# A change to a kernel

A Trainium2 kernel in raw Bass. Each change is traced through the code before it is run; then its result is given, and at the end why.

## The inputs

From the reference program:

~~~python
kernel_name = 'mk_seq_preln_d1_jaxref_r8_59ac3a'
~~~

The reference program's inputs, by name, type and shape:

~~~text
L0_attn_x: float32 [4, 1024, 128]
L0_attn_mask: bool [4, 256]
L0_attn_W_qk: float32 [128, 1024]
L0_attn_W_v: float32 [128, 128]
L0_attn_W_out: float32 [128, 128]
L0_attn_b_out: float32 [128]
L0_attn_conv: float32 [8, 21]
L0_ffn_ew: float32 [6, 3]
L0_ffn_act_w: float32 [6]
L0_ffn_We: float32 [20, 128, 128]
L0_ffn_be: float32 [20, 128]
L0_ffn_Wq: float32 [6, 128, 128]
L0_ffn_Wk: float32 [6, 128, 128]
L0_ffn_Wv: float32 [6, 128, 128]
L0_ffn_Wo: float32 [6, 128, 128]
L0_ffn_ln_g: float32 [128]
L0_ffn_ln_b: float32 [128]
~~~

## The kernel

This version passes the check below. Parts that the changes do not touch are left out, as marked.

~~~python
from contextlib import ExitStack
import numpy as np
import concourse.bass as bass
from concourse import mybir
F32 = mybir.dt.float32
F32R = mybir.dt.float32r
BF16 = mybir.dt.bfloat16
ACT = mybir.ActivationFunctionType
ALU = mybir.AluOpType
AX = mybir.AxisListType
P = 128
BATCH, TOK, DIM = 4, 1024, 128
HEADS, QUAD, DV = 8, 4, 16
SLOT = 32
CHUNK = 512
NCHUNK = TOK // CHUNK
KB = TOK // P
BPC = CHUNK // P
DQK = 64
MAXPOS = 10
NREL = 2 * MAXPOS + 1
SCALE_A = DQK ** -0.5
KROWS_A = 96
MROW_A = DQK
WIN = 2 * P + MAXPOS
EPS_X = 1e-5
EPS_G = 1e-6
NE = 512
HALF_STEPS = NCHUNK * KB
PIECES = QUAD * KB
NODES = 6
UNITS = NODES * BATCH
SCALE_B = DV ** -0.5
TERMS = ((0, 0), (0, 1), (1, 0), (1, 1), (0, 2), (2, 0))
MROW_B = DV * len(TERMS)
KROWS_B = MROW_B + 3
UNIT_STEPS = 2 * HALF_STEPS
PAIRS = (UNITS - 4) // 2
WP_COLS = 2 * P + 2
WF_COLS = 2 * P + 1
D16 = 16
def edges():
    at, out = 0, []
    for c in range(NODES):
        n = min(c + 1, 5)
        out.append((at + n - 1, at, at + n // 2))
        at += n
    return out
def side(kb, qc):
    r = kb - BPC * qc
    if r in (0, 1):
        return 0, 0, P * (r + 1) + MAXPOS, P - P * r
    if r in (2, 3):
        return 1, P * r - MAXPOS, CHUNK, 0
    if r == BPC:
        return 1, CHUNK - MAXPOS, CHUNK, 0
    if r == -1:
        return 0, 0, MAXPOS, 2 * P
    return (0 if r < 0 else 1), 0, 0, 0
def chain(eng, sem, base):
    n = [0]
    def link(ins):
        n[0] += 1
        ins.then_inc(sem, 1)
        eng.wait_ge(sem, base + n[0])
    return link
def program(nc, x, w_qk, w_v, w_out, b_out, conv, conv_rev, ew, act_w, We, be, Wq, Wk, Wv, Wo, ln_g, ln_b,
            ident, exchange, out):
    def dram(name, shape):
        return nc.dram_tensor(name, shape, F32, kind="Internal").ap()
# ... lines 71 to 77 left out
    partd = nc.dram_tensor("partd", [P, 2, 3, TOK], BF16, kind="Internal").ap()
    x_rows = x.rearrange("b (t p) d -> b p t d", p=P)
    out_rows = out.rearrange("b (t p) d -> b p t d", p=P)
    with ExitStack() as ctx:
        def psum(name, n):
            return ctx.enter_context(nc.psum_tensor(name, [P, n], F32))
# ... lines 84 to 87 left out
        sid = ctx.enter_context(nc.sbuf_tensor("ident_sb", [P, P], F32))
        stored = ctx.enter_context(nc.semaphore("node_stored"))
        with nc.sbuf_tensor("tab_scores", [P, 2, HEADS, WIN], F32) as tabS, \
                nc.sbuf_tensor("tab_maxima", [P, 2, HEADS, WIN], F32R) as tabM:
# ... lines 92 to 97 left out
def allocators(nc, ctx):
    def sb(name, shape, dt=F32):
        return ctx.enter_context(nc.sbuf_tensor(name, shape, dt))
    def sem(name):
        return ctx.enter_context(nc.semaphore(name))
    return sb, sem
def prelude(nc, psM, psS, psX, sid, exchange, x_rows, conv, conv_rev, ew, act_w, We, be, Wq, Wk, Wv, Wo, ident,
            xnt, ext, wpd, wvd, wfd, tabS, tabM):
    EDGES, EDGE = edges(), We.shape[0]
# ... lines 107 to 145 left out
        def table(n):
            return tabS[:, n // HEADS, n % HEADS] if n < 2 * HEADS else tabM[:, n // HEADS - 2, n % HEADS]
# ... lines 148 to 310 left out
def context_done(nc, dve, c32, den, inv, q, g, ring, o_copied, den_step, steady):
    copied, base = known(dve, g + 1), known(dve, 3 * g)
    dve.wait_ge(steady, 1)
    dve.wait_ge(o_copied, copied)
    link = chain(dve, den_step, base)
    link(nc.vector.transpose(den[:], c32[:, ring]))
    nc.vector.reciprocal(inv[:], den[:].rearrange("p (k r) -> p k r", r=SLOT)[:, :, DV * (1 - q)]).then_inc(den_step, 1)
def context_inverse(nc, dve, rec, inv, wide, q, g, cn_done, rec_ready, den_step, steady):
    there, spread = known(dve, 3 * g + 2), known(dve, 3 * g + 3)
    if not (isinstance(g, int) and g == 0):
        used = known(dve, g)
        dve.wait_ge(cn_done, used)
    dve.wait_ge(den_step, there)
    nc.vector.tensor_copy(wide[q][:, :, DV * q:DV * q + DV],
                          inv[:].unsqueeze(2).to_broadcast([P, CHUNK // SLOT, DV])).then_inc(den_step, 1)
    dve.wait_ge(steady, 1)
    dve.wait_ge(den_step, spread)
    nc.vector.transpose(rec[:], wide[q][:].rearrange("p k r -> p (k r)")).then_inc(rec_ready, 1)
def first_attention(nc, psM, psS, psO, psX, sid, x_rows, w_qk, w_v, w_out, b_out, conv, xnt, x1d, node, tabS, tabM,
                    stored):
    with ExitStack() as ctx:
# ... lines 332 to 377 left out
        PJ = 8
        PJ_ORDER = [(qk, j, c) for j in range(2) for qk in range(2) for c in range(NCHUNK)]
        TWICE_STEP = {2: 0, 3: 1, 5: 4, 6: 5}
        Q_PJ = [n for n in range(PJ) if not PJ_ORDER[n][0]]
        V_STEP, MT_STEP, FIRST_M, M_STEPS = 4, 15, 4, 11
        FO = {0: 5, 1: 11}
        FT = {0: 8, 1: 14}
        def pieces_at(s):
            first, last = (min(max(0, n), M_STEPS) for n in (s - FIRST_M, s - FIRST_M + 1))
            return range(PIECES * first // M_STEPS, PIECES * last // M_STEPS)
        def pj_bank(n):
            return psM[n % 4 // 2][:, CHUNK * (n % 2):CHUNK * (n % 2) + CHUNK]
        with nc.Block() as block:
# ... lines 391 to 403 left out
                def maxima(hh, q):
                    sp.wait_ge(mt_copied, hh + 1)
                    for k in range(2):
                        row = qlm[q][MROW_A + k:MROW_A + k + 1, :, :].bitcast(F32)
                        sp.dma_start(row.rearrange("o i (t n) -> o (i t) n", t=KB), mhl[:, k].bitcast(F32)).then_inc(mrow, D16)
                def x1_store(b, c):
                    f = NCHUNK * b + c
                    sp.wait_ge(x1_ready, f + 1)
                    sp.dma_start(x1d[one(f)].rearrange("o p t d -> (o p) t d"), x1[:]).then_inc(x1_out, D16)
                def node_store(b, c):
                    f = NCHUNK * b + c
                    sp.wait_ge(ft_copied, f + 1)
                    sp.dma_start(node[one(b), :, CHUNK * c:CHUNK * c + CHUNK].rearrange("o p n -> (o p) n"),
                                 nt[:]).then_inc(stored, D16)
                def load_rows(b, c):
                    f = NCHUNK * b + c
                    if not (isinstance(f, int) and f == 0):
                        sp.wait_ge(x1_out, f * D16)
                    sp.dma_start(x1[:], x_rows[one(b), :, BPC * c:BPC * c + BPC].rearrange("o p t d -> (o p) t d")
                                 ).then_inc(xr_in, D16)
# ... lines 424 to 449 left out
            def _(pe):
                def project(hh, q, n):
                    qk, j, c = PJ_ORDER[n]
                    if q == 0 and n == 0:
                        pe.wait_ge(xn_in, (hh // 2 + 1) * D16)
                    if n >= 4:
                        pe.wait_ge(pj_low, PJ * hh + n - 3)
                    elif n == 0 and not (isinstance(hh, int) and hh == 0):
                        pe.wait_ge(mx_done, PIECES * hh)
                    col = qk * HEADS * DQK + (QUAD * q + 2 * j) * DQK
                    pe.matmul(pj_bank(n), wqk[:, col:col + P], xnb[:, CHUNK * c:CHUNK * c + CHUNK],
                              start=True, stop=True).then_inc(pj_ready, 1)
                def values(hh, q):
                    for kb in range(KB):
                        ins = pe.matmul(psX[:, 64 * kb:64 * kb + 64], xnb[:, P * kb:P * kb + P],
                                        wv[:, 64 * q:64 * q + 64], start=True, stop=True)
                    ins.then_inc(v_ready, 1)
# ... lines 467 to 482 left out
                def turn_maxima(hh):
                    pe.wait_ge(mx_final, hh + 1)
                    pe.transpose(psX[0:PIECES, 0:P], mx[:], sid[:]).then_inc(mt_ready, 1)
# ... lines 486 to 503 left out
                def contexts(hh, q, s):
                    kb, g = s % KB, NCHUNK * hh + s // KB
                    if s == 0:
                        pe.wait_ge(v_copied, hh + 1)
                    pe.wait_ge(exp_done, QUAD * (HALF_STEPS * hh + s + 1))
                    if kb == 0 and not (isinstance(g, int) and g == 0):
                        pe.wait_ge(o_copied, g)
                    for i in range(QUAD):
                        ins = pe.matmul(psO[SLOT * i:SLOT * i + SLOT, :], vs[q][:, kb, i], pt[:, s % 2, i],
                                        start=kb == 0, stop=kb == KB - 1)
                    ins.then_inc(pv_done, 1)
                def output(b, c):
                    pe.wait_ge(cn_done, 2 * NCHUNK * b + NCHUNK + c + 1)
                    for t in range(BPC):
                        ins = pe.matmul(psX[:, P * t:P * t + P], cn[:, 1, c, P * t:P * t + P], wo[:],
                                        start=True, stop=True)
                    ins.then_inc(fo_ready, 1)
                def turn_rows(b, c):
                    pe.wait_ge(xh_ready, NCHUNK * b + c + 1)
                    for t in range(BPC):
                        ins = pe.transpose(psX[:, P * t:P * t + P], x1[:, t], sid[:])
                    ins.then_inc(ft_ready, 1)
                def half(hh, b, q, first, last):
                    for s in range(HALF_STEPS):
                        scores(hh, q, s, 0)
                        scores(hh, q, s, 1)
                        if not last:
                            for p in pieces_at(s)[:2]:
                                maxima(hh + 1, 1 - q, p)
                            if s < PJ // 2:
                                project(hh + 1, 1 - q, 2 * s)
                            if s == V_STEP:
                                pe.wait_ge(mt_copied, hh + 1)
                                values(hh + 1, 1 - q)
                            if s == MT_STEP:
                                if not (first and q == 0):
                                    pe.wait_ge(ft_copied, NCHUNK * b + q)
                                else:
                                    pe.wait_ge(v_copied, hh + 2)
                                turn_maxima(hh + 1)
                        if s == FO[q] and not (first and q == 0):
                            if last:
                                pe.wait_ge(mt_copied, hh + 1)
                            else:
                                pe.wait_ge(v_copied, hh + 2)
                            output(b - 1 + q, 1 - q)
                        if s == FT[q] and not (first and q == 0):
                            pe.wait_ge(fo_copied, NCHUNK * b + q)
                            turn_rows(b - 1 + q, 1 - q)
                        scores(hh, q, s, 2)
                        scores(hh, q, s, 3)
                        if not last and s < PJ // 2:
                            project(hh + 1, 1 - q, 2 * s + 1)
                        if s:
                            contexts(hh, q, s - 1)
                        elif not (first and q == 0):
                            contexts(hh - 1, 1 - q, HALF_STEPS - 1)
                        if not last:
                            for p in pieces_at(s)[2:]:
                                maxima(hh + 1, 1 - q, p)
# ... lines 564 to 586 left out
            def _(act):
                def high(hh, q, n):
                    qk, j, c = PJ_ORDER[n]
                    act.wait_ge(pj_ready, PJ * hh + n + 1)
                    for k in range(2):
                        ins = act.activation((qhh, khl)[qk][q][0:DQK, 2 * j + k, CHUNK * c:CHUNK * c + CHUNK],
                                             pj_bank(n)[DQK * k:DQK * k + DQK, :], ACT.Identity)
                    ins.then_inc(pj_high, 1)
                def twice(hh, q, n):
                    j, c = PJ_ORDER[n][1:]
                    heads, cols = slice(2 * j, 2 * j + 2), slice(CHUNK * c, CHUNK * c + CHUNK)
                    act.wait_ge(pj_high, PJ * hh + n + 1)
                    act.activation(qhh[q][DQK:P, heads, cols], qhh[q][0:DQK, heads, cols].bitcast(F32),
                                   ACT.Identity).then_inc(q_twice, 1)
                def values(hh, q):
                    act.wait_ge(v_ready, hh + 1)
                    act.activation(vs[q][:, :, :, DV * q:DV * q + DV], psX[:].rearrange("p (k i d) -> p k i d", k=KB, i=QUAD),
                                   ACT.Identity).then_inc(v_copied, 1)
                def root(b, c):
                    act.wait_ge(ve_ready, NCHUNK * b + c + 1)
                    act.activation(sd[:], mv[:, :, 1], ACT.Sqrt).then_inc(sd_ready, 1)
                def turned(b, c):
                    f = NCHUNK * b + c
                    act.wait_ge(ft_ready, f + 1)
                    if not (isinstance(f, int) and f == 0):
                        act.wait_ge(stored, f * D16)
                    act.activation(nt[:], psX[:], ACT.Identity).then_inc(ft_copied, 1)
                def context_copy(g, ring):
                    act.wait_ge(pv_done, KB * (g + 1))
                    if not (isinstance(g, int) and g < 2):
                        act.wait_ge(cn_done, g - 1)
                    act.activation(c32[:, ring], psO[:], ACT.Identity).then_inc(o_copied, 1)
                def half(hh, b, q, first, last):
                    begin = first and q == 0
                    for s in range(HALF_STEPS):
                        if s % KB == 1 and not (begin and s == 1):
                            context_copy(NCHUNK * hh + s // KB - 1, (s // KB + 1) % 2)
                        if not (begin and s < 2):
                            act.wait_ge(pv_done, HALF_STEPS * hh + s - 1)
                        at = (0, NREL - 1)[side(s % KB, s // KB)[0]]
                        for i in range(QUAD):
                            n = QUAD * s + i
                            act.wait_ge(s_ready, QUAD * HALF_STEPS * hh + n + 1)
                            act.activation(pt[:, s % 2, i], psS[n % 2][:], ACT.Exp, scale=SCALE_A,
                                           bias=cb[:, QUAD * q + i, at:at + 1]
                                           ).then_inc(exp_done, 1)
                            if i == 1:
                                if not last and s == V_STEP:
                                    values(hh + 1, 1 - q)
                                if s == FO[q] + 1 and not begin:
                                    root(b - 1 + q, 1 - q)
                                if s == FT[q] and not begin:
                                    turned(b - 1 + q, 1 - q)
                            if i == 0 and not last and s in TWICE_STEP:
                                twice(hh + 1, 1 - q, TWICE_STEP[s])
                            if i >= 2 and not last and s < PJ // 2:
                                high(hh + 1, 1 - q, 2 * s + i - 2)
                act.wait_ge(cb_in, D16)
                act.wait_ge(consts, 1)
                for n in range(PJ):
                    high(0, 0, n)
                for n in Q_PJ:
                    twice(0, 0, n)
                values(0, 0)
                half(0, 0, 0, True, False)
                half(1, 0, 1, True, False)
                with act.Fori(1, BATCH - 1) as b:
                    half(2 * b, b, 0, False, False)
                    half(2 * b + 1, b, 1, False, False)
                half(2 * BATCH - 2, BATCH - 1, 0, False, False)
                half(2 * BATCH - 1, BATCH - 1, 1, False, True)
                context_copy(2 * NCHUNK * BATCH - 1, 1)
                root(BATCH - 1, 1)
                turned(BATCH - 1, 1)
            @block.vector
            def _(dve):
                def low(hh, q, n):
                    qk, j, c = PJ_ORDER[n]
                    cols = slice(CHUNK * c, CHUNK * c + CHUNK)
                    dst = (qlm[q][0:DQK], khl[q][DQK:P])[qk]
                    dve.wait_ge(pj_high, PJ * hh + n + 1)
                    for k in range(2):
                        ins = nc.vector.tensor_tensor(dst[:, 2 * j + k, cols], pj_bank(n)[DQK * k:DQK * k + DQK, :],
                                                      (qhh, khl)[qk][q][0:DQK, 2 * j + k, cols].bitcast(F32),
                                                      ALU.subtract)
                    ins.then_inc(pj_low, 1)
                def maxima(hh, p):
                    dve.wait_ge(mx_ready, PIECES * hh + p + 1)
                    if p == 0 and not (isinstance(hh, int) and hh == 0):
                        dve.wait_ge(mx_final, hh)
                    nc.vector.tensor_reduce(mx2[:, p], psM[p % 2][:].rearrange("p (c n) -> p c n", c=NCHUNK), AX.X,
                                            ALU.max).then_inc(mx_done, 1)
                def maxima_final(hh, q):
                    dve.wait_ge(mx_done, PIECES * (hh + 1))
                    nc.vector.tensor_tensor(mx3[:], mx2[:], cm[:, QUAD * q:QUAD * q + QUAD].rearrange(
                        "p i t c -> p (i t) c"), ALU.add).then_inc(mx_biased, 1)
                    dve.wait_ge(mx_biased, hh + 1)
                    if not (isinstance(hh, int) and hh == 0):
                        dve.wait_ge(mt_ready, hh)
                    nc.vector.tensor_reduce(mx[:], mx3[:], AX.X, ALU.max).then_inc(mx_final, 1)
                def turned_maxima(hh):
                    dve.wait_ge(mt_ready, hh + 1)
                    if not (isinstance(hh, int) and hh == 0):
                        dve.wait_ge(mrow, 2 * hh * D16)
                    nc.vector.tensor_copy(mhl[:, 0], psX[0:PIECES, 0:P]).then_inc(mt_high, 1)
                    dve.wait_ge(mt_high, hh + 1)
                    nc.vector.tensor_tensor(mhl[:, 1], psX[0:PIECES, 0:P], mhl[:, 0].bitcast(F32),
                                            ALU.subtract).then_inc(mt_copied, 1)
# ... lines 695 to 713 left out
                def rows_norm(b, c):
                    f = NCHUNK * b + c
                    dve.wait_ge(sd_ready, f + 1)
                    nc.vector.reciprocal(rs[:], sd[:]).then_inc(rs_done, 1)
                    dve.wait_ge(rs_done, f + 1)
                    dve.wait_ge(x1_out, (f + 1) * D16)
                    for t in range(BPC):
                        ins = nc.vector.tensor_scalar(x1[:, t], x1[:, t], mv[:, t, 0:1], rs[:, t:t + 1],
                                                      ALU.subtract, ALU.mult)
                    ins.then_inc(xh_ready, 1)
                def half(hh, b, q, first, last):
                    begin = first and q == 0
                    for s in range(HALF_STEPS):
                        if not last:
                            for p in pieces_at(s)[:2]:
                                maxima(hh + 1, p)
                            if s < PJ // 2:
                                low(hh + 1, 1 - q, 2 * s)
                                low(hh + 1, 1 - q, 2 * s + 1)
                            if s == MT_STEP:
                                turned_maxima(hh + 1)
                        if s % KB == 1 and not (begin and s == 1):
                            context_done(nc, dve, c32, den, inv, q if s > KB else 1 - q, NCHUNK * hh + s // KB - 1, (s // KB + 1) % 2,
                                         o_copied, den_step, consts)
                        if s % KB == 2 and not (begin and s == 2):
                            context_inverse(nc, dve, rec, inv, wide, q if s > KB else 1 - q, NCHUNK * hh + s // KB - 1, cn_done,
                                            rec_ready, den_step, consts)
                        if s == FO[q] and not begin:
                            rows_out(b - 1 + q, 1 - q)
                        if s == FT[q] - 1 and not begin:
                            rows_norm(b - 1 + q, 1 - q)
                        if not last:
                            for p in pieces_at(s)[2:]:
                                maxima(hh + 1, p)
                            if s == MT_STEP - 1:
                                maxima_final(hh + 1, 1 - q)
# ... lines 750 to 777 left out
            def _(pool):
                def normalise(hh, q, c):
                    g = NCHUNK * hh + c
                    pool.wait_ge(rec_ready, g + 1)
                    if not (isinstance(hh, int) and hh < 2):
                        pool.wait_ge(fo_ready, hh - q - NCHUNK + c + 1)
                    if not q:
                        nc.gpsimd.tensor_tensor(cn[:, 0, c], c32[:, c], rec[:], ALU.mult).then_inc(cn_done, 1)
                        return
                    nc.gpsimd.tensor_tensor(cn[:, 1, c], c32[:, c], rec[:], ALU.mult).then_inc(cn_alone, 1)
                    pool.wait_ge(cn_alone, hh + c)
                    nc.gpsimd.tensor_tensor(cn[:, 1, c], cn[:, 1, c], cn[:, 0, c], ALU.add).then_inc(cn_done, 1)
                def again(hh, q, kb):
                    start = isinstance(hh, int) and hh == 0
                    if start and kb == 0:
                        pool.wait_ge(pj_high, PJ)
                    if not start:
                        used = known(pool, QUAD * (HALF_STEPS * (hh - 1) + KB + kb + 1))
                        pool.wait_ge(consts, 1)
                        pool.wait_ge(s_ready, used)
                    cols = slice(P * kb, P * kb + P)
                    nc.gpsimd.tensor_scalar(khm[0:DQK, :, cols], khl[q][0:DQK, :, cols].bitcast(F32), 0.0, None, ALU.add
                                            ).then_inc(k_again, 1)
                def half(hh, q, first, last):
                    if not (first and q == 0):
                        normalise(hh - 1, 1 - q, 1)
                    if not last:
                        for kb in range(2):
                            again(hh + 1, 1 - q, kb)
                    normalise(hh, q, 0)
                    if not last:
                        for kb in range(2, KB):
                            again(hh + 1, 1 - q, kb)
# ... lines 811 to 825 left out
def known(eng, value):
    return value if isinstance(value, int) else eng.snap(eng.to_reg(value))
def one(i):
    return slice(i, i + 1) if isinstance(i, int) else bass.ds(i, 1)
def graph(nc, psM, psS, psO, psX, sid, wpd, wvd, wfd, node, partd, stored):
    with ExitStack() as ctx:
# ... lines 832 to 849 left out
        ones = sem("b_ones")
        minus = sem("b_minus")
        p_in, v_in, f_in = sem("b_p_in"), sem("b_v_in"), sem("b_f_in")
        pj_ready, pj_copied, split_done, rest_done = (
            sem("b_pj_ready"), sem("b_pj_copied"), sem("b_split_done"), sem("b_rest_done"))
        spilled = sem("b_spilled")
        stacked = [sem("b_stacked0"), sem("b_stacked1")]
        v_ready, v_copied = sem("b_v_ready"), sem("b_v_copied")
        mx_ready, mx_done = sem("b_mx_ready"), sem("b_mx_done")
        mt_ready, mt_copied, mp_step, mp_done = sem("b_mt_ready"), sem("b_mt_copied"), sem("b_mp_step"), sem("b_mp_done")
        mrow = [sem("b_mrow0"), sem("b_mrow1")]
        s_ready, exp_done, pv_done = sem("b_s_ready"), sem("b_exp_done"), sem("b_pv_done")
        cn_alone = sem("b_cn_alone")
        o_copied, den_step, rec_ready, cn_done = sem("b_o_copied"), sem("b_den_step"), sem("b_rec_ready"), sem("b_cn_done")
        fin_ready, fin_copied = sem("b_fin_ready"), sem("b_fin_copied")
        PJ = 2 * NCHUNK
        NS = QUAD * UNIT_STEPS
        NM = 2 * PIECES
        NG = 2 * NCHUNK
        STACK = 2 * len(TERMS) * D16
        PER_STEP = NM // UNIT_STEPS
        PJ_STEP = {9: 0, 10: 1, 12: 2, 13: 3}
        V_STEP = {6: 0, 7: 1}
        MT1_STEP, FIN1_STEP, MT0_STEP, FIN0_STEP = 1, 4, 17, 28
        GROUP_STEP = {KB * g + 1: g for g in range(NG)}
        def is_first(u):
            return isinstance(u, int) and u == 0
        def split(eng, vec, w, n):
            qk, c = n // NCHUNK, n % NCHUNK
            cols = slice(CHUNK * c, CHUNK * c + CHUNK)
            eng.wait_ge(pj_copied, PJ * w + n + 1)
            if not (is_first(w) and n == 0):
                eng.wait_ge(split_done, PJ * w + n)
            vec.tensor_tensor(part[:, qk, 1, cols], full[:, qk, cols], part[:, qk, 0, cols], ALU.subtract)
            vec.tensor_tensor(rest[:], full[:, qk, cols], part[:, qk, 0, cols], ALU.subtract).then_inc(rest_done, 1)
            eng.wait_ge(rest_done, PJ * w + n + 1)
            vec.tensor_tensor(part[:, qk, 2, cols], rest[:], part[:, qk, 1, cols], ALU.subtract).then_inc(split_done, 1)
        with nc.Block() as block:
            @block.sync
            def _(sp):
                def row(t, i):
                    return t[one(i)].rearrange("o p n -> (o p) n")
                def at(value):
                    return known(sp, value)
                def load_projection(w):
                    used, there = at(PJ * w), at(NCHUNK * D16 * (w + 1))
                    c, query_at = at(w // BATCH), at(w)
                    key_at = at(w % BATCH + w // (5 * BATCH) * BATCH)
                    if not is_first(w):
                        sp.wait_ge(pj_copied, used)
                    sp.wait_ge(stored, there)
                    sp.dma_start(wp[:], row(wpd, c)).then_inc(p_in, D16)
                    sp.dma_start(xq[:], row(node, query_at)).then_inc(p_in, D16)
                    sp.dma_start(xk[:], row(node, key_at)).then_inc(p_in, D16)
                def load_values(w):
                    used, there = at(2 * w), at(NCHUNK * D16 * (w + 1))
                    c, value_at = at(w // BATCH), at((w // BATCH + 1) // 2 * BATCH + w % BATCH)
                    if not is_first(w):
                        sp.wait_ge(v_ready, used)
                    sp.wait_ge(stored, there)
                    sp.dma_start(wv[:], row(wvd, c)).then_inc(v_in, D16)
                    sp.dma_start(xv[:], row(node, value_at)).then_inc(v_in, D16)
                def load_residual(u):
                    used, c, query_at = at(NCHUNK * u), at(u // BATCH), at(u)
                    if not is_first(u):
                        sp.wait_ge(fin_copied, used)
                    sp.dma_start(wf[:], row(wfd, c)).then_inc(f_in, D16)
                    sp.dma_start(xf[:], row(node, query_at)).then_inc(f_in, D16)
                def spill(w):
                    sp.wait_ge(split_done, PJ * (w + 1))
                    sp.dma_start(partd, part[:]).then_inc(spilled, D16)
                def stack(w, par, q):
                    there = at(D16 * (w + 1))
                    free = at(NS * (w - 2) + NS // 2 * (q + 1))
                    if not (isinstance(w, int) and w < 2):
                        sp.wait_ge(s_ready, free)
                    sp.wait_ge(spilled, there)
                    for t, (a, b) in enumerate(TERMS):
                        for qk, dst, k in ((0, qs, a), (1, ks, b)):
                            src = partd[:, qk, k].rearrange("(h d) t -> d h t", d=DV)
                            sp.dma_start(dst[par][DV * t:DV * t + DV, QUAD * q:QUAD * q + QUAD, :],
                                         src[:, QUAD * q:QUAD * q + QUAD]).then_inc(stacked[q], D16)
                def maxima_rows(w, par, q):
                    sp.wait_ge(mp_done, 2 * w + q + 1)
                    for k in range(3):
                        dst = qs[par][MROW_B + k:MROW_B + k + 1, QUAD * q:QUAD * q + QUAD, :]
                        sp.dma_start(dst.rearrange("o i (t n) -> o (i t) n", t=KB), mpart[:, k]).then_inc(mrow[q], D16)
                def store(u, c):
                    ready, before = at(NCHUNK * u + c + 1), at(D16 * (NCHUNK * (u + BATCH) + c))
                    entry = at(u + BATCH)
                    sp.wait_ge(fin_copied, ready)
                    if not (is_first(u) and c == 0):
                        sp.wait_ge(stored, before)
                    sp.dma_start(node[one(entry), :, CHUNK * c:CHUNK * c + CHUNK].rearrange("o p n -> (o p) n"),
                                 nt[:, c]).then_inc(stored, D16)
                def unit(u, par, look):
                    if look >= 1:
                        stack(u + 1, 1 - par, 1)
                    if look >= 2:
                        load_projection(u + 2)
                    if look >= 1:
                        load_values(u + 1)
                    maxima_rows(u, par, 1)
                    if not is_first(u):
                        store(u - 1, 1)
                    load_residual(u)
                    if look >= 2:
                        spill(u + 2)
                        stack(u + 2, par, 0)
                    if look >= 1:
                        maxima_rows(u + 1, 1 - par, 0)
                    store(u, 0)
# ... lines 962 to 980 left out
            def _(pe):
                def project(w, n):
                    qk, c = n // NCHUNK, n % NCHUNK
                    if n == 0:
                        pe.wait_ge(p_in, 3 * D16 * (w + 1))
                    pe.matmul(psX[:], wp[:, P * qk:P * qk + P], (xq, xk)[qk][:, CHUNK * c:CHUNK * c + CHUNK],
                              start=True, stop=True).then_inc(pj_ready, 1)
                def values(w, n):
                    if n == 0:
                        pe.wait_ge(v_in, 2 * D16 * (w + 1))
                    for t in range(BPC):
                        kb = BPC * n + t
                        ins = pe.matmul(psX[:, P * t:P * t + P], xv[:, P * kb:P * kb + P], wv[:],
                                        start=True, stop=True)
                    ins.then_inc(v_ready, 1)
                def maxima(w, par, p):
                    h, qb = p // KB, p % KB
                    if p % PIECES == 0:
                        pe.wait_ge(stacked[p // PIECES], STACK * (w + 1))
                    if not (is_first(w) and p < 2):
                        pe.wait_ge(mx_done, NM * w + p - 1)
                    for kc in range(NCHUNK):
                        ins = pe.matmul(psM[p % 2][:, CHUNK * kc:CHUNK * kc + CHUNK],
                                        qs[par][0:MROW_B, h, P * qb:P * qb + P],
                                        ks[par][0:MROW_B, h, CHUNK * kc:CHUNK * kc + CHUNK], start=True, stop=True)
                    ins.then_inc(mx_ready, 1)
                def turn_maxima(w, q):
                    pe.wait_ge(mx_done, NM * w + PIECES * (q + 1))
                    pe.transpose(psX[0:PIECES, 0:P], mx[:, PIECES * q:PIECES * q + PIECES], sid[:]).then_inc(mt_ready, 1)
                def scores(u, par, s, i):
                    n = QUAD * s + i
                    if n % (NS // 2) == 0:
                        pe.wait_ge(mrow[s // HALF_STEPS], 3 * D16 * (u + 1))
                    if not (is_first(u) and n < 2):
                        pe.wait_ge(exp_done, NS * u + n - 1)
                    h, qc, kb = QUAD * (s // HALF_STEPS) + i, s // KB % NCHUNK, s % KB
                    pe.matmul(psS[n % 2][:], ks[par][0:KROWS_B, h, P * kb:P * kb + P],
                              qs[par][0:KROWS_B, h, CHUNK * qc:CHUNK * qc + CHUNK],
                              start=True, stop=True).then_inc(s_ready, 1)
                def contexts(u, par, s):
                    kb, g = s % KB, s // KB
                    if s == 0:
                        pe.wait_ge(v_copied, 2 * (u + 1))
                    pe.wait_ge(exp_done, NS * u + QUAD * (s + 1))
                    if kb == 0 and not (is_first(u) and g == 0):
                        pe.wait_ge(o_copied, NG * u + g)
                    for i in range(QUAD):
                        ins = pe.matmul(psO[SLOT * i:SLOT * i + SLOT, :], vs[par][:, kb, QUAD * (s // HALF_STEPS) + i],
                                        pt[:, s % 2, i], start=kb == 0, stop=kb == KB - 1)
                    ins.then_inc(pv_done, 1)
                def output(u, c):
                    pe.wait_ge(f_in, 2 * D16 * (u + 1))
                    pe.wait_ge(cn_done, NG * u + NCHUNK + c + 1)
                    pe.matmul(psX[:], wf[:, 0:P], xf[:, CHUNK * c:CHUNK * c + CHUNK], start=True, stop=False)
                    pe.matmul(psX[:], wf[:, P:2 * P], cn[:, 1, c], start=False, stop=True).then_inc(fin_ready, 1)
                def unit(u, par, look):
                    for s in range(UNIT_STEPS):
                        scores(u, par, s, 0)
                        scores(u, par, s, 1)
                        if look >= 1:
                            for p in range(PER_STEP * s, PER_STEP * (s + 1)):
                                maxima(u + 1, 1 - par, p)
                        if s == MT1_STEP:
                            if is_first(u):
                                pe.wait_ge(mt_copied, 1)
                            else:
                                pe.wait_ge(fin_copied, NCHUNK * u - 1)
                            turn_maxima(u, 1)
                        if s == FIN1_STEP and not is_first(u):
                            pe.wait_ge(mt_copied, 2 * (u + 1))
                            output(u - 1, 1)
                        if s in V_STEP and look >= 1:
                            if V_STEP[s]:
                                pe.wait_ge(v_copied, 2 * (u + 1) + 1)
                            elif is_first(u):
                                pe.wait_ge(mt_copied, 2)
                            else:
                                pe.wait_ge(fin_copied, NCHUNK * u)
                            values(u + 1, V_STEP[s])
                        if s in PJ_STEP and look >= 2:
                            if PJ_STEP[s]:
                                pe.wait_ge(pj_copied, PJ * (u + 2) + PJ_STEP[s])
                            else:
                                pe.wait_ge(v_copied, 2 * (u + 2))
                            project(u + 2, PJ_STEP[s])
                        if s == MT0_STEP and look >= 1:
                            if look >= 2:
                                pe.wait_ge(pj_copied, PJ * (u + 3))
                            else:
                                pe.wait_ge(v_copied, 2 * (u + 2))
                            turn_maxima(u + 1, 0)
                        if s == FIN0_STEP:
                            if look >= 1:
                                pe.wait_ge(mt_copied, 2 * (u + 1) + 1)
                            else:
                                pe.wait_ge(fin_copied, NCHUNK * u)
                            output(u, 0)
                        scores(u, par, s, 2)
                        scores(u, par, s, 3)
                        if s:
                            contexts(u, par, s - 1)
                        elif not is_first(u):
                            contexts(u - 1, 1 - par, UNIT_STEPS - 1)
                for n in range(PJ):
# ... lines 1085 to 1087 left out
                for n in range(2):
                    if n:
                        pe.wait_ge(v_copied, n)
                    else:
                        pe.wait_ge(pj_copied, PJ)
                    values(0, n)
                for p in range(NM):
                    maxima(0, 0, p)
                    if p % PJ == PJ - 1 and p < PJ * PJ:
                        n = p // PJ
                        if n:
                            pe.wait_ge(pj_copied, PJ + n)
                        else:
                            pe.wait_ge(v_copied, 2)
                        project(1, n)
                    if p == PIECES + 1:
                        pe.wait_ge(pj_copied, 2 * PJ)
                        turn_maxima(0, 0)
                pe.wait_ge(minus, 1)
                unit(0, 0, 2)
                with pe.Fori(0, PAIRS) as i:
                    unit(2 * i + 1, 1, 2)
                    unit(2 * i + 2, 0, 2)
                unit(UNITS - 3, 1, 2)
                unit(UNITS - 2, 0, 1)
                unit(UNITS - 1, 1, 0)
                contexts(UNITS - 1, 1, UNIT_STEPS - 1)
                pe.wait_ge(fin_copied, NCHUNK * UNITS - 1)
                output(UNITS - 1, 1)
            @block.scalar
            def _(act):
                def project(w, n):
                    qk, c = n // NCHUNK, n % NCHUNK
                    cols = slice(CHUNK * c, CHUNK * c + CHUNK)
                    act.wait_ge(pj_ready, PJ * w + n + 1)
                    if n == 0 and not is_first(w):
                        act.wait_ge(stacked[1], STACK * w)
                    act.activation(full[:, qk, cols], psX[:], ACT.Identity, bias=wp[:, 2 * P + qk:2 * P + qk + 1])
                    act.activation(part[:, qk, 0, cols], psX[:], ACT.Identity,
                                   bias=wp[:, 2 * P + qk:2 * P + qk + 1]).then_inc(pj_copied, 1)
                def values(w, par, n):
                    act.wait_ge(v_ready, 2 * w + n + 1)
                    for q in range(2):
                        heads = slice(QUAD * q, QUAD * q + QUAD)
                        ins = act.activation(vs[par][:, BPC * n:BPC * n + BPC, heads, DV * q:DV * q + DV],
                                             psX[:].rearrange("p (k h d) -> p k h d", k=BPC, h=HEADS)[:, :, heads],
                                             ACT.Identity)
                    ins.then_inc(v_copied, 1)
                def turned_maxima(w, q):
                    act.wait_ge(mt_ready, 2 * w + q + 1)
                    if q:
                        act.wait_ge(mrow[0], 3 * D16 * (w + 1))
                    elif not is_first(w):
                        act.wait_ge(mrow[1], 3 * D16 * w)
                    act.activation(m32[:], psX[0:PIECES, 0:P], ACT.Identity)
                    act.activation(mpart[:, 0], psX[0:PIECES, 0:P], ACT.Identity).then_inc(mt_copied, 1)
                def output(u, c):
                    act.wait_ge(fin_ready, NCHUNK * u + c + 1)
                    if not is_first(u):
                        act.wait_ge(stored, D16 * (NCHUNK * (u - 1 + BATCH) + c + 1))
                    act.activation(nt[:, c], psX[:], ACT.Identity, bias=wf[:, 2 * P:2 * P + 1]).then_inc(fin_copied, 1)
                def context_copy(u, g):
                    act.wait_ge(pv_done, UNIT_STEPS * u + KB * (g + 1))
                    if not (is_first(u) and g < 2):
                        act.wait_ge(cn_done, NG * u + g - 1)
                    act.activation(c32[:, g % 2], psO[:], ACT.Identity).then_inc(o_copied, 1)
                def unit(u, par, look):
                    for s in range(UNIT_STEPS):
                        if s in GROUP_STEP and not (is_first(u) and s == 1):
                            if s == 1:
                                context_copy(u - 1, NG - 1)
                            else:
                                context_copy(u, GROUP_STEP[s] - 1)
                        if not (is_first(u) and s < 2):
                            act.wait_ge(pv_done, UNIT_STEPS * u + s - 1)
                        for i in range(QUAD):
                            n = QUAD * s + i
                            act.wait_ge(s_ready, NS * u + n + 1)
                            act.activation(pt[:, s % 2, i], psS[n % 2][:], ACT.Exp, scale=SCALE_B
                                           ).then_inc(exp_done, 1)
                            if i == QUAD - 1:
                                if s == MT1_STEP:
                                    turned_maxima(u, 1)
                                if s == MT0_STEP and look >= 1:
                                    turned_maxima(u + 1, 0)
                                if s == FIN1_STEP and not is_first(u):
                                    output(u - 1, 1)
                                if s in V_STEP and look >= 1:
                                    values(u + 1, 1 - par, V_STEP[s])
                                if s in PJ_STEP and look >= 2:
                                    project(u + 2, PJ_STEP[s])
                                if s == FIN0_STEP:
                                    output(u, 0)
                for n in range(PJ):
                    project(0, n)
                act.wait_ge(ones, 1)
                for n in range(2):
                    values(0, 0, n)
                for n in range(PJ):
                    project(1, n)
                turned_maxima(0, 0)
                unit(0, 0, 2)
                with act.Fori(0, PAIRS) as i:
                    unit(2 * i + 1, 1, 2)
                    unit(2 * i + 2, 0, 2)
                unit(UNITS - 3, 1, 2)
                unit(UNITS - 2, 0, 1)
                unit(UNITS - 1, 1, 0)
                context_copy(UNITS - 1, NG - 1)
                output(UNITS - 1, 1)
            @block.vector
            def _(dve):
                def maxima(w, p):
                    dve.wait_ge(mx_ready, NM * w + p + 1)
                    if p % PIECES == 0 and not is_first(w):
                        dve.wait_ge(mt_ready, 2 * w - 1 + p // PIECES)
                    nc.vector.tensor_reduce(mx[:, p:p + 1], psM[p % 2][:], AX.X, ALU.max).then_inc(mx_done, 1)
                def unit(u, par, look):
                    for s in range(UNIT_STEPS):
                        if look >= 1:
                            for p in range(PER_STEP * s, PER_STEP * (s + 1)):
                                maxima(u + 1, p)
                        if s in GROUP_STEP and not (is_first(u) and s == 1):
                            g = GROUP_STEP[s] - 1
                            context_done(nc, dve, c32, den, inv, g // 2 % 2, NG * u + g, g % 2, o_copied, den_step, ones)
                        if s - 1 in GROUP_STEP and not (is_first(u) and s == 2):
                            g = GROUP_STEP[s - 1] - 1
                            context_inverse(nc, dve, rec, inv, wide, g // 2 % 2, NG * u + g, cn_done, rec_ready, den_step, ones)
                for i in range(2):
                    nc.vector.memset(wide[i][:], 0.0)
# ... lines 1218 to 1233 left out
                unit(UNITS - 1, 1, 0)
                context_done(nc, dve, c32, den, inv, 1, NG * UNITS - 1, 1, o_copied, den_step, ones)
                context_inverse(nc, dve, rec, inv, wide, 1, NG * UNITS - 1, cn_done, rec_ready, den_step, ones)
            @block.gpsimd
            def _(pool):
                def split_maxima(w, q):
                    pool.wait_ge(mt_copied, 2 * w + q + 1)
                    nc.gpsimd.tensor_tensor(mpart[:, 1], m32[:], mpart[:, 0], ALU.subtract)
                    nc.gpsimd.tensor_tensor(mrest[:], m32[:], mpart[:, 0], ALU.subtract).then_inc(mp_step, 1)
                    pool.wait_ge(mp_step, 2 * w + q + 1)
                    nc.gpsimd.tensor_tensor(mpart[:, 2], mrest[:], mpart[:, 1], ALU.subtract).then_inc(mp_done, 1)
                def normalise(u, g):
                    pool.wait_ge(rec_ready, NG * u + g + 1)
                    if not is_first(u):
                        pool.wait_ge(fin_ready, NCHUNK * (u - 1) + g % 2 + 1)
                    c = g % 2
                    if g < 2:
                        nc.gpsimd.tensor_tensor(cn[:, 0, c], c32[:, c], rec[:], ALU.mult).then_inc(cn_done, 1)
                        return
                    nc.gpsimd.tensor_tensor(cn[:, 1, c], c32[:, c], rec[:], ALU.mult).then_inc(cn_alone, 1)
                    pool.wait_ge(cn_alone, NCHUNK * u + c + 1)
                    nc.gpsimd.tensor_tensor(cn[:, 1, c], cn[:, 1, c], cn[:, 0, c], ALU.add).then_inc(cn_done, 1)
                def unit(u, look):
                    if not is_first(u):
                        normalise(u - 1, NG - 1)
                    split_maxima(u, 1)
                    if look >= 2:
                        split(pool, nc.gpsimd, u + 2, 0)
                    normalise(u, 0)
                    if look >= 2:
                        for n in range(1, PJ):
                            split(pool, nc.gpsimd, u + 2, n)
                    normalise(u, 1)
                    if look >= 1:
                        split_maxima(u + 1, 0)
                    normalise(u, 2)
# ... lines 1270 to 1278 left out
                unit(UNITS - 1, 0)
                normalise(UNITS - 1, NG - 1)
def finish(nc, psM, sid, node, x1d, ln_g, ln_b, out_rows):
    with ExitStack() as ctx:
# ... lines 1283 to 1297 left out
        LINKS = 3
# ... lines 1299 to 1314 left out
            def _(pe):
                for b in range(BATCH):
                    pe.wait_ge(n_in[b % 2], (b // 2 + 1) * D16)
                    if b >= 2:
                        pe.wait_ge(scaled, b - 1)
                    for t in range(KB):
                        ins = pe.transpose(psM[b % 2][:, P * t:P * t + P], nin[:, b % 2, P * t:P * t + P], sid[:])
                    ins.then_inc(turned, 1)
            @block.scalar
            def _(act):
                for b in range(BATCH):
                    act.wait_ge(ve_ready, b + 1)
                    act.activation(sd[:], mv[:, :, 1], ACT.Sqrt).then_inc(sd_ready, 1)
# ... lines 1328 to 1351 left out
                def each(k):
                    return gb[:, k].unsqueeze(1).to_broadcast([P, KB, DIM])
                def based_on(b):
                    pool.wait_ge(x_in[b], NCHUNK * D16)
                    nc.gpsimd.tensor_tensor(yb[:, b], x1[:, b], each(1), ALU.add).then_inc(based, 1)
# ... lines 1357 to 1368 left out
_IN = ("L0_attn_x", "L0_attn_W_qk", "L0_attn_W_v", "L0_attn_W_out", "L0_attn_b_out", "L0_attn_conv", "conv_reversed",
       "L0_ffn_ew", "L0_ffn_act_w", "L0_ffn_We", "L0_ffn_be", "L0_ffn_Wq", "L0_ffn_Wk", "L0_ffn_Wv", "L0_ffn_Wo",
       "L0_ffn_ln_g", "L0_ffn_ln_b", "identity", "exchange")
def kernel(**inputs):
# ... lines 1373 to 1380 left out
    for name in _IN:
        arrays[f"in_{name}"] = given[name]
        args.append(nc.dram_tensor(f"in_{name}", given[name].shape, F32, kind="ExternalInput").ap())
    out = nc.dram_tensor("out_0", (BATCH, TOK, DIM), F32, kind="ExternalOutput").ap()
# ... lines 1385 to 1387 left out
~~~

## The check

Each version is built for the chip and then run in the instruction-level simulator with its race detector on. The run must end, and the outputs must be finite and agree with the reference within bounds. A version can fail by a data race, a semaphore race, a deadlock, NaN or inf, wrong values, a read of memory that it has not written, or a refusal by the build. The simulator fills memory that was never written with NaN and refuses most reads of bytes that still belong to an earlier tile.

## Change 1, to the kernel above

~~~diff
--- before.py
+++ after.py
@@ -619,8 +619,6 @@
                 def half(hh, b, q, first, last):
                     begin = first and q == 0
                     for s in range(HALF_STEPS):
-                        if s % KB == 1 and not (begin and s == 1):
-                            context_copy(NCHUNK * hh + s // KB - 1, (s // KB + 1) % 2)
                         if not (begin and s < 2):
                             act.wait_ge(pv_done, HALF_STEPS * hh + s - 1)
                         at = (0, NREL - 1)[side(s % KB, s // KB)[0]]
@@ -637,6 +635,8 @@
                                     root(b - 1 + q, 1 - q)
                                 if s == FT[q] and not begin:
                                     turned(b - 1 + q, 1 - q)
+                            if i == 1 and s % KB == 1 and not (begin and s == 1):
+                                context_copy(NCHUNK * hh + s // KB - 1, (s // KB + 1) % 2)
                             if i == 0 and not last and s in TWICE_STEP:
                                 twice(hh + 1, 1 - q, TWICE_STEP[s])
                             if i >= 2 and not last and s < PJ // 2:
@@ -868,8 +868,8 @@
         NG = 2 * NCHUNK
         STACK = 2 * len(TERMS) * D16
         PER_STEP = NM // UNIT_STEPS
-        PJ_STEP = {9: 0, 10: 1, 12: 2, 13: 3}
-        V_STEP = {6: 0, 7: 1}
+        PJ_STEP = {9: 0, 11: 1, 13: 2, 15: 3}
+        V_STEP = {5: 0, 7: 1}
         MT1_STEP, FIN1_STEP, MT0_STEP, FIN0_STEP = 1, 4, 17, 28
         GROUP_STEP = {KB * g + 1: g for g in range(NG)}
         def is_first(u):
@@ -1123,6 +1123,9 @@
                     if n == 0 and not is_first(w):
                         act.wait_ge(stacked[1], STACK * w)
                     act.activation(full[:, qk, cols], psX[:], ACT.Identity, bias=wp[:, 2 * P + qk:2 * P + qk + 1])
+                def high(n):
+                    qk, c = n // NCHUNK, n % NCHUNK
+                    cols = slice(CHUNK * c, CHUNK * c + CHUNK)
                     act.activation(part[:, qk, 0, cols], psX[:], ACT.Identity,
                                    bias=wp[:, 2 * P + qk:2 * P + qk + 1]).then_inc(pj_copied, 1)
                 def values(w, par, n):
@@ -1153,11 +1156,6 @@
                     act.activation(c32[:, g % 2], psO[:], ACT.Identity).then_inc(o_copied, 1)
                 def unit(u, par, look):
                     for s in range(UNIT_STEPS):
-                        if s in GROUP_STEP and not (is_first(u) and s == 1):
-                            if s == 1:
-                                context_copy(u - 1, NG - 1)
-                            else:
-                                context_copy(u, GROUP_STEP[s] - 1)
                         if not (is_first(u) and s < 2):
                             act.wait_ge(pv_done, UNIT_STEPS * u + s - 1)
                         for i in range(QUAD):
@@ -1165,6 +1163,11 @@
                             act.wait_ge(s_ready, NS * u + n + 1)
                             act.activation(pt[:, s % 2, i], psS[n % 2][:], ACT.Exp, scale=SCALE_B
                                            ).then_inc(exp_done, 1)
+                            if i == 1 and s in GROUP_STEP and not (is_first(u) and s == 1):
+                                if s == 1:
+                                    context_copy(u - 1, NG - 1)
+                                else:
+                                    context_copy(u, GROUP_STEP[s] - 1)
                             if i == QUAD - 1:
                                 if s == MT1_STEP:
                                     turned_maxima(u, 1)
@@ -1176,15 +1179,19 @@
                                     values(u + 1, 1 - par, V_STEP[s])
                                 if s in PJ_STEP and look >= 2:
                                     project(u + 2, PJ_STEP[s])
+                            if i == 1 and s - 1 in PJ_STEP and look >= 2:
+                                high(PJ_STEP[s - 1])
                                 if s == FIN0_STEP:
                                     output(u, 0)
                 for n in range(PJ):
                     project(0, n)
+                    high(n)
                 act.wait_ge(ones, 1)
                 for n in range(2):
                     values(0, 0, n)
                 for n in range(PJ):
                     project(1, n)
+                    high(n)
                 turned_maxima(0, 0)
                 unit(0, 0, 2)
                 with act.Fori(0, PAIRS) as i:
~~~

### Trace

1. The diff's hunks in order.
- First attention, ACT `half`: `context_copy` leaves the top of the step and goes behind the exp of `i == 1` (psO, c32, `pv_done`, `cn_done`, `o_copied`).
- Graph constants: `PJ_STEP` becomes {9:0, 11:1, 13:2, 15:3}, `V_STEP` becomes {5:0, 7:1}; PE and ACT share them (psX, `pj_copied`, `v_copied`).
- ACT `project`: split in two. `project` keeps the `full` write, and new `high(n)` writes `part[:, qk, 0]` and increments `pj_copied`.
- Graph ACT `unit`: top-of-step `context_copy` removed.
- The same call put behind the exp of `i == 1`.
- New block `if i == 1 and s - 1 in PJ_STEP and look >= 2: high(...)`, inserted just above the lines of `FIN0_STEP`; preamble loops call `high(n)` after `project`.

2. First attention, hh=0, s=9. Can the later copy starve PE? ACT runs exps 36 and 37, then `act.wait_ge(pv_done, KB * (g + 1))` with g=0, value 8. PE issues `contexts(hh, q, s - 1)` for step 7 during step 8, so 8 arrives. In step 9 PE issues scores 0 and 1 before anything that needs the copy, and `contexts(0,0,8)` waits `o_copied` >= 1 after scores 2 and 3. The body of `scores` is left out; with two psS buffers, score 3 needs exp 37, which precedes the copy. PE's first two maxima pieces of step 9 precede `context_done` on DVE as well, so DVE can serve them before waiting for `o_copied`. No cycle appears.

3. Does the moved copy lose an ordering? It still waits `pv_done` before reading psO and `cn_done` >= g-1 before writing `c32[:, ring]`. PE's next write to psO still waits `o_copied`. The waits travel with the function. At s=1 of hh=1, g=1: value 16, and `contexts(hh - 1, 1 - q, 15)` is issued at PE step 0. At the end, the stand-alone `context_copy(2 * NCHUNK * BATCH - 1, 1)` remains. Root steps 6, 12 and turned steps 8, 14 never meet s=1 or 9. Closed by the wait lines inside `context_copy`.

4. Graph, moved `context_copy`. For u=0 the groups with s=9, 17, 25 copy g=0, 1, 2, needing `pv_done` 8, 16, 24; each was issued at PE step 8, 16, 24. For u=1, s=1: copy (0,3) needs 32, from `contexts(u - 1, 1 - par, 31)` at PE unit 1, step 0. All are issued before the point where ACT waits.

5. New step numbers and psX. In unit 0 PE uses psX at 1 (turn maxima), 5, 7 (values), 9, 11, 13, 15 (project), 17 (turn maxima), 28 (output). Project n=1 at 11 waits `pj_copied` >= PJ*2+1 = 9. ACT runs `project(2,0)` at step 9 after i=3, and `high(0)` at step 10 after i=1, which gives 9 before PE's step 11 needs it. The last, `high(3)`, falls at s=16, i=1, giving 12; PE at 17 waits `PJ * (u + 3)` = 12. Values at 5 wait `mt_copied` 2 (u=0) or `fin_copied` 2u (later), the latter one step after FIN1 at 4. The order of users is unchanged, and one step separates producer and reader.

6. Is `part` safe under `high`? Its guard, `act.wait_ge(stacked[1], STACK * w)`, is in `project` for n=0, earlier on the same ACT queue. ScalarE is strict FIFO according to the Trainium skill's PSUM page. Pool's `split` waits for `pj_copied`, now raised by `high`, behind the `full` write of the same n on that FIFO. `high` uses names it defines itself, and `wp` is held until `load_projection` sees `pj_copied`. The operands are those of the old instruction, thus legal. Nothing is lost here.

7. Indentation around the inserted `high` block. Before the change, `if s == FIN0_STEP:` belonged to `if i == QUAD - 1:`. After it the text is:
`if i == 1 and s - 1 in PJ_STEP and look >= 2:`
`    high(PJ_STEP[s - 1])`
`    if s == FIN0_STEP:`
`        output(u, 0)`
The unchanged lines keep their deeper column, so they now belong to the new `if`. Can the branch hold at s=28? It asks for s-1=27 in {9, 11, 13, 15}, which is false; the branch holds only at s=10, 12, 14, 16, where `s == FIN0_STEP` is false. Hence ACT never emits `output(u, 0)` for any u.

8. Who else raises `fin_copied`? Among the printed lines, only ACT's `output` does: `act.activation(nt[:, c], psX[:], ...).then_inc(fin_copied, 1)`. The remaining calls are `output(u - 1, 1)` at step 4 for u >= 1, and the closing `output(UNITS - 1, 1)`. So through all of unit 0 `fin_copied` stays 0.

9. Unit 0 by hand. PE reaches step 28, waits `mt_copied` >= 3 (turned maxima for unit 1, from step 17), issues the output matmuls for (0,0), and raises `fin_ready` to 1. ACT does not consume it. Steps 29 to 31 finish, since their waits concern exp, maxima and contexts. SP's `store(0, 0)` waits `fin_copied` >= 1 and stalls.

10. Unit 1, first pass of `pe.Fori(0, PAIRS)`, u=1. Step 0 runs. At step 1 PE issues scores 0 and 1 and maxima, then `s == MT1_STEP` gives `pe.wait_ge(fin_copied, NCHUNK * u - 1)`, that is >= 1. ACT does exps n=4 and 5, the copy (0,3), then waits `s_ready` >= 128+6+1 for n=6. PE issues that score only after its wait. ACT's next increment of `fin_copied` is at step 4, i=3, beyond this point. PE waits for ACT and ACT for PE, on every schedule. Could a leftover path free it? No printed other engine increments `fin_copied`, and the left-out lines of the graph's ACT section are none: its body is printed whole.

11. Does a race or wrong value come first? psX after step 28 of unit 0 is next written behind the blocked wait, so no conflict occurs before the hang. `nt` is not written. Steps 2 to 6 found no earlier fault.

12. Ranking: the lost `output(u, 0)` is certain and stops PE, ACT and SP early in the graph's second unit. The moved copies and the split projection look sound. The forecast is a hang.

Verdict before the run: it deadlocks (chance of passing: 2 in 100).

### Result

The version deadlocked.

~~~text
DeadlockException: Deadlock detected!
simulate(): machine quiescent with 7 timeline(s) still parked — deadlock:
  Core 0: PE waits for ACT, ACT waits for PE.
  The program has branches, so an instruction said to be still to come may never run.
  Core 0: PE is stuck at I-17927 (FusedRegOps, just before kernel.py:1009): b_fin_copied (Sem208) is 0 and must be >= 1. ACT I-13405 (Activation, kernel.py:1151) would add 1, but comes 36 instructions after I-13317, where ACT is stuck; 5 more instructions would add to it.
  Core 0: ACT is stuck at I-13317 (Activation, kernel.py:1164): b_s_ready (Sem199) is 134 and must be >= 135. PE I-9000 (Matmult, kernel.py:1017) adds 1 on each pass of its loop, and PE is stuck in that loop at I-17927; 639 more instructions would add to it.
  Core 0: PL is stuck at I-17971 (FusedRegOps, just before kernel.py:1260): b_rec_ready (Sem205) is 3 and must be >= 4. DVE I-16020 (StreamTranspose, kernel.py:328) would add 1, but comes 7 instructions after I-16000, where DVE is stuck; 20 more instructions would add to it.
  Core 0: DVE is stuck at I-16000 (TensorReduce, kernel.py:1211): b_mx_ready (Sem191) is 132 and must be >= 133. PE I-9014 (Matmult, kernel.py:1003) adds 1 on each pass of its loop, and PE is stuck in that loop at I-17927; 255 more instructions would add to it.
  Core 0: SP is stuck at I-7597 (DMACopy, kernel.py:943): b_fin_copied (Sem208) is 0 and must be >= 1. ACT I-13405 (Activation, kernel.py:1151) would add 1, but comes 36 instructions after I-13317, where ACT is stuck; 5 more instructions would add to it.
~~~

## Trying a fix

Steps 7 to 10 found this fault. PE's unmet `b_fin_copied` >= 1 and ACT's `b_s_ready` 134 of 135 are the unit 1 cycle of step 10; SP waits for the same lost increment. The repair must return `output(u, 0)` to the `QUAD - 1` branch, before `high`.

~~~diff
--- before.py
+++ after.py
@@ -1180,8 +1180,8 @@
                                 if s in PJ_STEP and look >= 2:
                                     project(u + 2, PJ_STEP[s])
+                                if s == FIN0_STEP:
+                                    output(u, 0)
                             if i == 1 and s - 1 in PJ_STEP and look >= 2:
                                 high(PJ_STEP[s - 1])
-                                if s == FIN0_STEP:
-                                    output(u, 0)
                 for n in range(PJ):
                     project(0, n)
~~~

`output(u, 0)` is again issued at step 28, so `fin_copied` reaches 1 before PE's wait in unit 1, and `store(0, 0)` can start. The new risk is a fault hidden until now in later units. There `high` raises `pj_copied` one step after each projection, before PE reuses psX at 11, 13, 15 and 17, and values at 5 wait for the output of step 4. Both hold, so a pass is likely. Chance of passing: 94 in 100.

The patched version passed the check.

The run confirms that `output(u, 0)` back at step 28 ends the hang, and the rest of the change passed with it, not run on a chip. The patch cures the fault and gives up no part of the change. One correction: "before `high`" is not required, as a separate `if i == QUAD - 1:` behind it would also do.

## Why change 1 failed

The deciding rule, from the code and the message, is that a wait needs a reachable increment. Before the change `if s == FIN0_STEP:` stood under `if i == QUAD - 1:`, a branch that every step enters, so the increment came in each unit. A chip would likely hang too (not run): the Trainium skill's page on hangs lists unsatisfiable semaphore waits as a cause.

The trace in hindsight. Step 7 decided it, and steps 8 to 10 carried it to the exact wait pair. Step 2 leaned on the left-out body of `scores`, and step 10's "No printed other engine" left unseen lines of the other engines open; the message, which names ACT's activation as the adder, fits it. The patched version keeps the moved `context_copy`, the split `project` and the new step numbers, so the simulator accepts what steps 2 to 6 closed; that says nothing of the chip.

To carry over. When a block is inserted in the middle of a chain of nested `if`s, check which parent the unchanged lines below it now have, and whether their condition can still hold there; then look for waits on any increment that has become unreachable.
